# Graph message passing with edge MLP weights, scatter-add and row normalisation

A Trainium2 kernel in raw Bass, and a series of changes to it. Each change is traced through the code, then its result is given.

The kernel walks 98 units of four 128-edge tiles, with two buffer slots chosen by the parity of the unit. Pool gathers sender rows by indirect DMA and, `LAG` steps later, scatter-adds that unit's messages into two accumulators in DRAM, the first `LONE` units into `acc[1]` only. TensorE transposes, runs the edge MLP, sums edges with equal receivers and projects the messages; ScalarE evacuates PSUM and applies Silu; VectorE builds the receiver matrix, the scatter rows and the tensor products. Counting semaphores order each producer against its consumer and each reuse of a slot. When all scatters have landed, the accumulators are added chunk by chunk, each row is normalised, and the result is stored.

## The inputs

The reference program's inputs, by name, type and shape:

~~~text
x: float32 [50000, 128]
src: int32 [50000]
dst: int32 [50000]
edge_attr_3: float32 [50000, 3]
edge_weight: float32 [50000]
L0_gnn_W_up0: float32 [32, 32]
L0_gnn_W_up1: float32 [32, 32]
L0_gnn_mlp_w0: float32 [8, 64]
L0_gnn_mlp_b0: float32 [64]
L0_gnn_mlp_w1: float32 [64, 64]
L0_gnn_mlp_b1: float32 [64]
L0_gnn_mlp_w2: float32 [64, 128]
L0_gnn_mlp_b2: float32 [128]
L0_gnn_W_out0: float32 [64, 32]
L0_gnn_W_out1: float32 [64, 32]
~~~

## The kernel

This version passes the check below.

~~~python
from contextlib import ExitStack
import concourse.bass as bass
from concourse import mybir
from concourse.alu_op_type import AluOpType as ALU
F32 = mybir.dt.float32
I32 = mybir.dt.int32
ACT = mybir.ActivationFunctionType
AX_X = mybir.AxisListType.X
P = 128
N = 50000
E = 50000
D = 128
MUL = 32
NB = 8
HID = 64
AVG = 16.0
EPS = 1e-5
PITCH = -(-E // P)
LAST = E - (P - 1) * PITCH
G = 4
UNITS = -(-PITCH // G)
UNITS += UNITS % 2
TILES = UNITS * G
LAG = 3
LONE = 9
MIDW = 9 * MUL
ROWS = 13
CHUNK = P * ROWS
CHUNKS = N // CHUNK
REST = N - CHUNKS * CHUNK
ZCOLS = 2500
assert (LONE + LAG) % 2 == 0 and UNITS > LONE + LAG
assert N * D % (P * ZCOLS) == 0 and CHUNKS % 2 == 0 and REST <= P
def bass_gnn(nc, x, src, dst, edge_vec, edge_len, W_up0, W_up1, w0, b0, w1, b1, w2, b2, W_out0, W_out1, out):
    acc = [nc.dram_tensor(f"acc{m}", (N + P, D), F32, kind="Internal").ap() for m in range(2)]
    ctx = ExitStack()
    with ctx:
        def sb(name, shape, dt=F32):
            return ctx.enter_context(nc.sbuf_tensor(name, shape, dt))
        def psum(name, shape):
            return ctx.enter_context(nc.psum_tensor(name, shape, F32))
        def sem(name):
            return ctx.enter_context(nc.semaphore(name))
        ident = sb("ident", [P, P])
        earlier = sb("earlier", [P, P])
        dump_row = sb("dump_row", [P, TILES], I32)
        dump_rowf = sb("dump_rowf", [P, G])
        zeros = sb("zeros", [P, ZCOLS])
        centers = sb("centers", [P, NB])
        up_raw = sb("up_raw", [P, D])
        up = sb("up", [P, D])
        mlp0 = sb("mlp0", [G * NB, 2, 2 * HID])
        mlp1 = sb("mlp1", [2 * HID, 2 * HID])
        mlp2 = sb("mlp2", [2 * HID, 2, D])
        bias0 = sb("bias0", [2 * HID, 1])
        bias1 = sb("bias1", [2 * HID, 1])
        bias2 = sb("bias2", [P, D])
        out_raw = sb("out_raw", [P, 2, D])
        outw = sb("outw", [P, 2, D])
        src_all = sb("src_all", [P, TILES], I32)
        dst_int = sb("dst_int", [P, TILES], I32)
        dst_all = sb("dst_all", [P, TILES])
        index = sb("index", [P, UNITS + LAG, 2, G], I32)
        vec_all = sb("vec_all", [P, TILES, 3])
        vec_sq = sb("vec_sq", [P, TILES, 3])
        norm = sb("norm", [P, TILES])
        len_all = sb("len_all", [P, TILES])
        len_clip = sb("len_clip", [P, TILES])
        basis_all = sb("basis_all", [P, TILES, NB])
        index_now = sb("index_now", [P, 2, 2, G], I32)
        sender = sb("sender", [P, 2, G, D])
        basis = sb("basis", [P, 2, G * NB])
        dst_now = sb("dst_now", [P, 2, G])
        basisT = sb("basisT", [G * NB, 2, P])
        senderT = sb("senderT", [P, 2, G * P])
        hid0 = sb("hid0", [2 * HID, 2, 2 * P])
        hid1 = sb("hid1", [2 * HID, 2, 2 * P])
        same = sb("same", [P, 2, G, P])
        junk = sb("junk", [P, 2, G, P])
        count = sb("count", [P, 2, G])
        rowf = sb("rowf", [P, 2, G])
        wts = sb("wts", [P, 2, G, D])
        mid = sb("mid", [P, 2, G, MIDW])
        proj = sb("proj", [P, 2, G, 3 * MUL])
        dot = sb("dot", [P, 2, G, MUL])
        sumT = sb("sumT", [P, 2, G, 2, P])
        msg = sb("msg", [P, 2, G, D])
        part0 = sb("part0", [P, 2, ROWS, D])
        part1 = sb("part1", [P, 2, ROWS, D])
        total = sb("total", [P, 2, ROWS, D])
        normed = sb("normed", [P, 2, ROWS, D])
        stats = sb("stats", [P, 2, ROWS, 6])
        mean = sb("mean", [P, 2, ROWS])
        half_gap = sb("half_gap", [P, 2, ROWS])
        gap_sq = sb("gap_sq", [P, 2, ROWS])
        var = sb("var", [P, 2, ROWS])
        std = sb("std", [P, 2, ROWS])
        rstd = sb("rstd", [P, 2, ROWS])
        shift = sb("shift", [P, 2, ROWS])
        eps = sb("eps", [P, 1])
        ps_hid = psum("ps_hid", [P, 4, P])
        ps_sT = psum("ps_sT", [P, G * P])
        ps_up = psum("ps_up", [P, G, D])
        ps_wts = psum("ps_wts", [P, G, D])
        ps_dst = psum("ps_dst", [P, G, P])
        ps_sum = [psum(f"ps_sum{r}", [P, 2, 2, P]) for r in range(2)]
        ps_msg = psum("ps_msg", [P, G, D])
        cleared = sem("cleared")
        consts = sem("consts")
        loaded = sem("loaded")
        edges_in = sem("edges_in")
        acc_init = [sem(f"acc_init{m}") for m in range(2)]
        dve_pre = sem("dve_pre")
        act_pre = sem("act_pre")
        prepared = sem("prepared")
        weights = sem("weights")
        zeroed = sem("zeroed")
        index_in = sem("index_in")
        pool_staged = sem("pool_staged")
        pool_passed = sem("pool_passed")
        gathered = [sem(f"gathered{b}") for b in range(2)]
        basis_staged = sem("basis_staged")
        basisT_ps = sem("basisT_ps")
        senderT_ps = sem("senderT_ps")
        dst_ps = sem("dst_ps")
        basisT_ready = sem("basisT_ready")
        senderT_ready = sem("senderT_ready")
        hid0_ps = sem("hid0_ps")
        hid0_ready = sem("hid0_ready")
        hid1_ps = sem("hid1_ps")
        hid1_ready = sem("hid1_ready")
        up_ps = sem("up_ps")
        wts_ps = sem("wts_ps")
        same_ready = sem("same_ready")
        rows_ready = sem("rows_ready")
        dve_step = sem("dve_step")
        dve_step_dot = sem("dve_step_dot")
        wts_ready = sem("wts_ready")
        mid_ready = sem("mid_ready")
        sum_ps = [sem(f"sum_ps{r}") for r in range(2)]
        sum_ready = [sem(f"sum_ready{r}") for r in range(2)]
        msg_ps = sem("msg_ps")
        msg_ready = sem("msg_ready")
        scattered = [[sem(f"scattered{b}_{i}") for i in range(G)] for b in range(2)]
        parts_in = [sem(f"parts_in{b}") for b in range(2)]
        total_ready = sem("total_ready")
        stat_step = sem("stat_step")
        var_ready = sem("var_ready")
        std_ready = sem("std_ready")
        shift_ready = sem("shift_ready")
        normed_ready = sem("normed_ready")
        stored = [sem(f"stored{b}") for b in range(2)]
        block = ctx.enter_context(nc.Block())
        WEIGHT_DMAS = 1 + 3 + G + 2 + 2 + 4 + 1 + 4
        ACC_DMAS = [2, 1 + N * D // (P * ZCOLS)]
        SPANS = [(0, 112), (112, 15)]
        def column(v):
            return v.rearrange("(k a) -> k a", a=1)
        def wide(a, axis, n):
            a = a.unsqueeze(axis)
            shape = list(a.shape)
            shape[axis] = n
            return a.broadcast_to(shape)
        @block.sync
        def _(sp):
            sp.wait_ge(zeroed, 1)
            for m in range(2):
                sp.dma_start(acc[m][N:N + P, :], zeros[:, 0:D]).then_inc(acc_init[m], 16)
            for k in range(N * D // (P * ZCOLS)):
                rows = acc[1][0:N, :].rearrange("n d -> (n d)")[k * P * ZCOLS:(k + 1) * P * ZCOLS]
                sp.dma_start(rows.rearrange("(p f) -> p f", p=P), zeros[:, :]).then_inc(acc_init[1], 16)
            sp.dma_start(acc[0][0:N, :].rearrange("n d -> (n d)").rearrange("(p f) -> p f", p=P),
                         x.rearrange("n d -> (n d)").rearrange("(p f) -> p f", p=P)).then_inc(acc_init[0], 16)
            for i in range(2, G):
                for b in range(2):
                    sp.wait_ge(scattered[b][i], 8 * UNITS)
            def load(c, b, first):
                if not first:
                    sp.wait_ge(total_ready, c - 1)
                for part, a in ((part0, acc[0]), (part1, acc[1])):
                    sp.dma_start(part[:, b, :, :].rearrange("p r d -> p (r d)"),
                                 a[bass.ds(c * CHUNK, CHUNK), :].rearrange("(p r) d -> p (r d)", p=P)
                                 ).then_inc(parts_in[b], 16)
            def store(c, b):
                sp.wait_ge(normed_ready, c + 1)
                sp.dma_start(out[bass.ds(c * CHUNK, CHUNK), :].rearrange("(p r) d -> p (r d)", p=P),
                             normed[:, b, :, :].rearrange("p r d -> p (r d)")).then_inc(stored[b], 16)
            load(0, 0, True)
            load(1, 1, True)
            with sp.Fori(0, CHUNKS // 2 - 1) as i:
                for b in range(2):
                    load(2 * i + 2 + b, b, False)
                    store(2 * i + b, b)
            sp.wait_ge(total_ready, CHUNKS - 1)
            for part, a in ((part0, acc[0]), (part1, acc[1])):
                sp.dma_start(part[0:REST, 0, 0, :], a[CHUNKS * CHUNK:N, :]).then_inc(parts_in[0], 16)
            for b in range(2):
                store(CHUNKS - 2 + b, b)
            sp.wait_ge(normed_ready, CHUNKS + 1)
            sp.dma_start(out[CHUNKS * CHUNK:N, :], normed[0:REST, 0, 0, :]).then_inc(stored[0], 16)
            sp.wait_ge(stored[0], 16 * (CHUNKS // 2 + 1))
            sp.wait_ge(stored[1], 16 * (CHUNKS // 2))
        @block.gpsimd
        def _(pool):
            pool.memset(src_all[:, :], 0).then_inc(cleared, 1)
            pool.iota(dump_row[:, :], [[0, TILES]], base=N, channel_multiplier=1).then_inc(cleared, 1)
            pool.memset(len_all[:, :], 0.0).then_inc(cleared, 1)
            pool.memset(vec_all[:, :, :], 0.0).then_inc(cleared, 1)
            pool.wait_ge(cleared, 4)
            pool.tensor_copy(dst_int[:, :], dump_row[:, :]).then_inc(cleared, 1)
            for a in (up_raw[:, :], mlp0[:, :, :], mlp1[:, :], mlp2[:, :, :]):
                pool.memset(a, 0.0)
            pool.memset(out_raw[:, :, :], 0.0).then_inc(consts, 1)
            for k in range(NB):
                pool.memset(centers[:, k:k + 1], k / (NB - 1))
            pool.memset(ident[:, :], 0.0)
            pool.memset(eps[:, :], EPS)
            pool.memset(earlier[:, :], 1.0).then_inc(consts, 1)
            pool.wait_ge(consts, 2)
            pool.affine_select(out=ident[:, :], in_=ident[:, :], compare_op=ALU.not_equal, fill=1.0,
                               base=0, pattern=[[-1, P]], channel_multiplier=1).then_inc(consts, 1)
            pool.affine_select(out=earlier[:, :], in_=earlier[:, :], compare_op=ALU.is_gt, fill=0.0,
                               base=0, pattern=[[-1, P]], channel_multiplier=1).then_inc(consts, 1)
            def stage(s, b, gathers=True, scatters=True, reused=True):
                if reused:
                    pool.wait_ge(gathered[b], 8 * G * ((min(s, UNITS) if isinstance(s, int) else s) - b))
                if scatters:
                    pool.wait_ge(rows_ready, s - LAG + 1)
                first, last = (0 if gathers else 1), (2 if scatters else 1)
                pool.tensor_copy(index_now[:, b, first:last, :], index[:, bass.ds(s, 1), first:last, :]
                                 .rearrange("p s a i -> p (s a) i")).then_inc(pool_staged, 1)
            def step(s, b, gathers=True, scatters=True, reused=True, lone=False, begins=False, following=None):
                v, c = s - LAG, 1 - b
                pool.wait_ge(pool_staged, s + 1)
                if gathers and reused:
                    pool.wait_ge(senderT_ps, s - 1)
                if scatters:
                    pool.wait_ge(msg_ready, v + 1)
                pool.sem_inc(pool_passed, 1)
                for i in range(G):
                    if gathers:
                        pool.indirect_dma_start(sender[:, b, i, :], None, x,
                                                bass.IndirectOffsetOnAxis(ap=index_now[:, b, 0, i:i + 1], axis=0)
                                                ).then_inc(gathered[b], 16)
                    if scatters:
                        back = 1 if lone else 2
                        if i >= back:
                            pool.wait_ge(scattered[c][i - back], 8 * (v - c) + 16)
                            pool.sem_inc(pool_passed, 1)
                        elif not begins:
                            pool.wait_ge(scattered[b][G + i - back], 8 * (v - c) + 16 * c)
                            pool.sem_inc(pool_passed, 1)
                        m = 1 if lone else i % 2
                        pool.indirect_dma_start(acc[m], bass.IndirectOffsetOnAxis(ap=index_now[:, b, 1, i:i + 1],
                                                                                  axis=0),
                                                msg[:, c, i, :], None, compute_op=ALU.add
                                                ).then_inc(scattered[c][i], 16)
                    if i == 1 and following is not None:
                        stage(s + 1, 1 - b, **following)
            pool.wait_ge(index_in, 1)
            stage(0, 0, scatters=False, reused=False)
            for s in range(LAG):
                step(s, s % 2, scatters=False, reused=s >= 2,
                     following=dict(scatters=s + 1 >= LAG, reused=s + 1 >= 2))
            pool.wait_ge(acc_init[1], 16 * ACC_DMAS[1])
            step(LAG, LAG % 2, lone=True, begins=True, following={})
            with pool.Fori(2, (LONE + LAG) // 2) as j:
                for b in range(2):
                    step(2 * j + b, b, lone=True, following={})
            pool.wait_ge(acc_init[0], 16 * ACC_DMAS[0])
            with pool.Fori((LONE + LAG) // 2, UNITS // 2 - 1) as j:
                for b in range(2):
                    step(2 * j + b, b, following={})
            for s in range(UNITS - 2, UNITS + LAG):
                step(s, s % 2, gathers=s < UNITS,
                     following=dict(gathers=s + 1 < UNITS) if s + 1 < UNITS + LAG else None)
            def add(c, k, rows=ROWS, parts=P):
                b = k % 2
                pool.wait_ge(parts_in[b], c * 16 + 32 - 16 * b)
                if k >= 2:
                    pool.wait_ge(normed_ready, c - 1)
                pool.tensor_tensor(total[0:parts, b, 0:rows, :], part0[0:parts, b, 0:rows, :],
                                   part1[0:parts, b, 0:rows, :], ALU.add).then_inc(total_ready, 1)
            for c in range(2):
                add(c, c)
            with pool.Fori(1, CHUNKS // 2) as j:
                for k in range(2):
                    add(2 * j + k, 2 + k)
            add(CHUNKS, CHUNKS, 1, REST)
        @block.tensor
        def _(pe):
            pe.wait_ge(consts, 4)
            pe.wait_ge(weights, 5)
            pe.wait_ge(loaded, 16 * WEIGHT_DMAS)
            def turn(u, k):
                b = k % 2
                pe.wait_ge(basis_staged, u + 1)
                if k >= 1:
                    pe.wait_ge(hid1_ready, u)
                pe.transpose(ps_hid[0:G * NB, 2, :], basis[:, b, :], ident[:, :]).then_inc(basisT_ps, 1)
                if k >= 1:
                    pe.wait_ge(same_ready, u)
                for i in range(G):
                    mm = pe.transpose(ps_dst[:, i, :], dst_now[:, b, i:i + 1].broadcast_to([P, P]), ident[:, :])
                mm.then_inc(dst_ps, 1)
                pe.wait_ge(gathered[b], u * (16 * G // 2) + 16 * G - 16 * G * b // 2)
                if k >= 1:
                    pe.wait_ge(senderT_ready, u)
                for i in range(G):
                    mm = pe.transpose(ps_sT[:, P * i:P * (i + 1)], sender[:, b, i, :], ident[:, :])
                mm.then_inc(senderT_ps, 1)
            def hidden0(u, k):
                b = k % 2
                pe.wait_ge(basisT_ready, u + 1)
                for q in range(2):
                    mm = pe.matmul(ps_hid[:, q, :], mlp0[:, q, :], basisT[:, b, :], start=True, stop=True)
                mm.then_inc(hid0_ps, 1)
            def hidden1(u, k):
                pe.wait_ge(hid0_ready, u + 1)
                pe.matmul(ps_hid[:, 2:4, :], mlp1[:, :], hid0[:, k % 2, :], start=True, stop=True
                          ).then_inc(hid1_ps, 1)
            def project_up(u, k):
                b = k % 2
                pe.wait_ge(senderT_ready, u + 1)
                if k >= 1:
                    pe.wait_ge(mid_ready, u)
                for i in range(G):
                    mm = pe.matmul(ps_up[:, i, :], senderT[:, b, P * i:P * (i + 1)], up[:, :], start=True, stop=True)
                mm.then_inc(up_ps, 1)
            def radial(u, k):
                b = k % 2
                pe.wait_ge(hid1_ready, u + 1)
                for i in range(G):
                    mm = pe.matmul(ps_wts[:, i, :], hid1[:, b, P * (i // 2):P * (i // 2 + 1)], mlp2[:, i % 2, :],
                                   start=True, stop=True)
                mm.then_inc(wts_ps, 1)
            def sums(v, k, r):
                b = k % 2
                if r == 0:
                    pe.wait_ge(mid_ready, v + 1)
                if k >= 1:
                    pe.wait_ge(sum_ready[r], v)
                for i in range(2):
                    for h in range(2):
                        mm = pe.matmul(ps_sum[r][:, i, h, :], mid[:, b, 2 * r + i, P * h:P * (h + 1)],
                                       same[:, b, 2 * r + i, :], start=True, stop=True)
                mm.then_inc(sum_ps[r], 1)
            def project_out(v, k):
                b = k % 2
                if k >= 1:
                    pe.wait_ge(msg_ready, v)
                for i in range(G):
                    if i % 2 == 0:
                        pe.wait_ge(sum_ready[i // 2], v + 1)
                    for h in range(2):
                        mm = pe.matmul(ps_msg[:, i, :], sumT[:, b, i, h, :], outw[:, h, :],
                                       start=(h == 0), stop=(h == 1))
                mm.then_inc(msg_ps, 1)
            def unit(u, k, tail=False):
                if not tail:
                    turn(u, k)
                    hidden0(u, k)
                if k >= 1:
                    sums(u - 1, k - 1, 0)
                if not tail:
                    hidden1(u, k)
                if k >= 1:
                    sums(u - 1, k - 1, 1)
                    project_out(u - 1, k - 1)
                if not tail:
                    project_up(u, k)
                    radial(u, k)
            for u in range(2):
                unit(u, u)
            with pe.Fori(1, UNITS // 2) as j:
                for k in range(2):
                    unit(2 * j + k, 4 + k)
            unit(UNITS, UNITS, tail=True)
        @block.scalar
        def _(act):
            act.wait_ge(cleared, 5)
            for a, v, w in ((src_all, src, 1), (dst_int, dst, 1), (len_all, edge_len, 1), (vec_all, edge_vec, 3)):
                flat = v if w == 1 else v.rearrange("e c -> (e c)")
                to = a if w == 1 else a[:, :, :].rearrange("p t c -> p (t c)")
                for p0, n in SPANS:
                    act.dma_start(to[p0:p0 + n, 0:PITCH * w],
                                 flat[p0 * PITCH * w:(p0 + n) * PITCH * w].rearrange("(p t) -> p t", p=n)
                                 ).then_inc(edges_in, 16)
                act.dma_start(to[P - 1:P, 0:LAST * w],
                             flat[(P - 1) * PITCH * w:E * w].rearrange("(p t) -> p t", p=1)).then_inc(edges_in, 16)
            act.wait_ge(consts, 1)
            act.dma_start(up_raw[0:MUL, 0:MUL], W_up0).then_inc(loaded, 16)
            for c in range(3):
                rows = up_raw[MUL + c:MUL + c + 3 * (MUL - 1) + 1:3, MUL * (c + 1):MUL * (c + 2)]
                act.dma_start(rows, W_up1).then_inc(loaded, 16)
            for i in range(G):
                act.dma_start(mlp0[NB * i:NB * (i + 1), i // 2, HID * (i % 2):HID * (i % 2 + 1)], w0
                             ).then_inc(loaded, 16)
            for s in range(2):
                half = slice(HID * s, HID * (s + 1))
                act.dma_start(mlp1[half, half], w1).then_inc(loaded, 16)
                act.dma_start(mlp2[half, s, :], w2).then_inc(loaded, 16)
                act.dma_start(bias0[half, :], column(b0)).then_inc(loaded, 16)
                act.dma_start(bias1[half, :], column(b1)).then_inc(loaded, 16)
            act.dma_start(bias2[:, :], b2.partition_broadcast(P)).then_inc(loaded, 16)
            for h in range(2):
                for k in range(2):
                    w = W_out0 if h == 0 and k == 0 else W_out1
                    act.dma_start(out_raw[2 * MUL * k:2 * MUL * (k + 1), h, MUL * (2 * h + k):MUL * (2 * h + k + 1)], w
                                 ).then_inc(loaded, 16)
            act.wait_ge(dve_pre, 1)
            act.activation(norm[:, :], norm[:, :], ACT.Sqrt).then_inc(act_pre, 1)
            act.wait_ge(dve_pre, 4)
            act.activation(basis_all[:, :, :], basis_all[:, :, :], ACT.Square, scale=float(NB - 1)
                           ).then_inc(act_pre, 1)
            act.wait_ge(act_pre, 2)
            act.activation(basis_all[:, :, :], basis_all[:, :, :], ACT.Exp, scale=-0.5).then_inc(act_pre, 1)
            act.wait_ge(loaded, 16 * WEIGHT_DMAS)
            act.mul(up[:, :], up_raw[:, :], MUL ** -0.5).then_inc(weights, 1)
            by = 1.0 / (AVG * (2 * MUL) ** 0.5)
            for k in range(4):
                for h in range(2):
                    rows = slice(MUL * k, MUL * (k + 1))
                    y = 3 ** 0.5 if k == 2 or (k == 0 and h == 1) else 1.0
                    mm = act.mul(outw[rows, h, :], out_raw[rows, h, :], by * y)
                mm.then_inc(weights, 1)
            def stage(u, k):
                b = k % 2
                act.copy(basis[:, b, :].rearrange("p (i k) -> p i k", k=NB), basis_all[:, bass.ds(u * G, G), :])
                act.copy(dst_now[:, b, :], dst_all[:, bass.ds(u * G, G)]).then_inc(basis_staged, 1)
            def sums_out(v, k, r):
                b = k % 2
                act.wait_ge(sum_ps[r], v + 1)
                act.copy(sumT[:, b, 2 * r:2 * r + 2, :, :], ps_sum[r][:, :, :, :]).then_inc(sum_ready[r], 1)
            def msg_out(v, k):
                b = k % 2
                act.wait_ge(msg_ps, v + 1)
                if k >= 2:
                    for i in range(2, G):
                        act.wait_ge(scattered[b][i], 8 * (v - b))
                act.copy(msg[:, b, :, 0:MUL], ps_msg[:, :, 0:MUL])
                act.copy(msg[:, b, :, MUL:D].rearrange("p i (k c) -> p i c k", c=3),
                         ps_msg[:, :, MUL:D].rearrange("p i (c k) -> p i c k", c=3)).then_inc(msg_ready, 1)
            def unit(u, k, tail=False, last=False):
                b = k % 2
                if not tail:
                    act.wait_ge(basisT_ps, u + 1)
                    act.copy(basisT[:, b, :], ps_hid[0:G * NB, 2, :]).then_inc(basisT_ready, 1)
                    act.wait_ge(senderT_ps, u + 1)
                    act.copy(senderT[:, b, :], ps_sT[:, :]).then_inc(senderT_ready, 1)
                    if not last:
                        stage(u + 2, k)
                    act.wait_ge(hid0_ps, u + 1)
                    act.activation(hid0[:, b, :], ps_hid[:, 0:2, :].rearrange("p q e -> p (q e)"), ACT.Silu,
                                   bias=bias0[:, :]).then_inc(hid0_ready, 1)
                if k >= 1:
                    sums_out(u - 1, k - 1, 0)
                if not tail:
                    act.wait_ge(hid1_ps, u + 1)
                    act.activation(hid1[:, b, :], ps_hid[:, 2:4, :].rearrange("p q e -> p (q e)"), ACT.Silu,
                                   bias=bias1[:, :]).then_inc(hid1_ready, 1)
                if k >= 1:
                    sums_out(u - 1, k - 1, 1)
                    msg_out(u - 1, k - 1)
            act.wait_ge(prepared, 3)
            stage(0, 0)
            stage(1, 1)
            for u in range(2):
                unit(u, u)
            with act.Fori(1, UNITS // 2 - 1) as j:
                for k in range(2):
                    unit(2 * j + k, 4 + k)
            for u in range(UNITS - 2, UNITS):
                unit(u, u, last=True)
            unit(UNITS, UNITS, tail=True)
            def normalise(c, k, rows=ROWS, parts=P):
                b = k % 2
                act.wait_ge(var_ready, c + 1)
                act.activation(std[0:parts, b, 0:rows], var[0:parts, b, 0:rows], ACT.Sqrt, bias=eps[0:parts, :]
                               ).then_inc(std_ready, 1)
                act.wait_ge(shift_ready, c + 1)
                if k >= 2:
                    act.wait_ge(stored[b], c * 8 - 8 * b)
                for r in range(rows):
                    mm = act.activation(normed[0:parts, b, r, :], total[0:parts, b, r, :], ACT.Identity,
                                        scale=rstd[0:parts, b, r:r + 1], bias=shift[0:parts, b, r:r + 1])
                mm.then_inc(normed_ready, 1)
            for c in range(2):
                normalise(c, c)
            with act.Fori(1, CHUNKS // 2) as j:
                for k in range(2):
                    normalise(2 * j + k, 2 + k)
            normalise(CHUNKS, CHUNKS, 1, REST)
        @block.vector
        def _(dve):
            dve.memset(zeros[:, :], 0.0).then_inc(zeroed, 1)
            dve.wait_ge(edges_in, 16 * 12)
            dve.tensor_copy(index[:, 0:UNITS, 0, :], src_all[:, :].rearrange("p (s i) -> p s i", i=G)
                            ).then_inc(index_in, 1)
            dve.wait_ge(consts, 4)
            dve.tensor_tensor(vec_sq[:, :, :], vec_all[:, :, :], vec_all[:, :, :], ALU.mult).then_inc(prepared, 1)
            dve.wait_ge(prepared, 1)
            dve.tensor_reduce(norm[:, :], vec_sq[:, :, :], AX_X, ALU.add).then_inc(dve_pre, 1)
            dve.tensor_copy(dump_rowf[:, :], dump_row[:, 0:G]).then_inc(dve_pre, 1)
            dve.tensor_scalar(len_clip[:, :], len_all[:, :], 0.0, 1.0, ALU.max, ALU.min).then_inc(dve_pre, 1)
            dve.wait_ge(dve_pre, 3)
            dve.tensor_tensor(basis_all[:, :, :], wide(len_clip[:, :], 2, NB), wide(centers[:, :], 1, TILES),
                              ALU.subtract).then_inc(dve_pre, 1)
            dve.tensor_scalar(len_all[:, :], len_all[:, :], 1.0, NB ** 0.5, ALU.is_le, ALU.mult).then_inc(dve_pre, 1)
            dve.tensor_copy(dst_all[:, :], dst_int[:, :]).then_inc(prepared, 1)
            dve.wait_ge(act_pre, 1)
            dve.tensor_scalar(norm[:, :], norm[:, :], 1e-12, None, ALU.add).then_inc(dve_pre, 1)
            dve.wait_ge(dve_pre, 6)
            dve.reciprocal(norm[:, :], norm[:, :]).then_inc(dve_pre, 1)
            dve.wait_ge(dve_pre, 7)
            dve.tensor_tensor(vec_all[:, :, :], vec_all[:, :, :], wide(norm[:, :], 2, 3), ALU.mult
                              ).then_inc(dve_pre, 1)
            dve.wait_ge(act_pre, 3)
            dve.tensor_tensor(basis_all[:, :, :], basis_all[:, :, :], wide(len_all[:, :], 2, NB), ALU.mult
                              ).then_inc(prepared, 1)
            dve.wait_ge(dve_pre, 8)
            dve.wait_ge(loaded, 16 * WEIGHT_DMAS)
            def equal_receivers(u, k):
                b = k % 2
                dst_col = dst_all[:, bass.ds(u * G, G)]
                dve.wait_ge(dst_ps, u + 1)
                if k >= 2:
                    dve.wait_ge(sum_ps[1], u - 1)
                dve.tensor_tensor(same[:, b, :, :], ps_dst[:, :, :], wide(dst_col, 2, P), ALU.is_equal
                                  ).then_inc(same_ready, 1)
                dve.wait_ge(same_ready, u + 1)
                for i in range(G):
                    mm = dve.tensor_tensor_reduce(junk[:, b, i, :], same[:, b, i, :], earlier[:, :], 1.0, 0.0,
                                                  ALU.mult, ALU.add, count[:, b, i:i + 1])
                mm.then_inc(dve_step, 1)
                dve.tensor_tensor(rowf[:, b, :], dump_rowf[:, :], dst_col, ALU.subtract).then_inc(dve_step, 1)
                dve.wait_ge(dve_step, 5 * u + 2)
                dve.scalar_tensor_tensor(out=rowf[:, b, :], in0=count[:, b, :], scalar=1.0, in1=rowf[:, b, :],
                                         op0=ALU.min, op1=ALU.mult).then_inc(dve_step, 1)
                dve.wait_ge(dve_step, 5 * u + 3)
                dve.tensor_tensor(index[:, bass.ds(u + LAG, 1), 1, :].rearrange("p s i -> p (s i)"), rowf[:, b, :],
                                  dst_col, ALU.add).then_inc(rows_ready, 1)
            def products(u, k):
                b = k % 2
                y = vec_all[:, bass.ds(u * G, G), :]
                w, md = wts[:, b, :, :], mid[:, b, :, :]
                s, v = ps_up[:, :, 0:MUL], ps_up[:, :, MUL:D].rearrange("p i (c k) -> p i c k", c=3)
                pairs = md[:, :, 0:8 * MUL].rearrange("p i (c k) -> p i c k", c=4)
                pj = proj[:, b, :, :].rearrange("p i (c k) -> p i c k", c=3)
                dve.wait_ge(wts_ps, u + 1)
                dve.tensor_tensor(w, ps_wts[:, :, :], wide(bias2[:, :], 1, G), ALU.add).then_inc(wts_ready, 1)
                dve.wait_ge(up_ps, u + 1)
                dve.tensor_tensor(pj, v, wide(y, 3, MUL), ALU.mult).then_inc(dve_step, 1)
                dve.wait_ge(wts_ready, u + 1)
                dve.tensor_tensor(md[:, :, 0:MUL], w[:, :, 0:MUL], s, ALU.mult)
                dve.tensor_tensor(md[:, :, 8 * MUL:9 * MUL], w[:, :, MUL:2 * MUL], s, ALU.mult
                                  ).then_inc(dve_step, 1)
                dve.tensor_tensor(pairs[:, :, 1:4, MUL:2 * MUL], v, wide(w[:, :, 2 * MUL:3 * MUL], 2, 3), ALU.mult)
                dve.wait_ge(dve_step, 5 * u + 5)
                dve.tensor_reduce(dot[:, b, :, :], pj.rearrange("p i c k -> p i k c"), AX_X, ALU.add
                                  ).then_inc(dve_step_dot, 1)
                dve.tensor_tensor(pairs[:, :, 1:4, 0:MUL], wide(md[:, :, 8 * MUL:9 * MUL], 2, 3), wide(y, 3, MUL),
                                  ALU.mult)
                dve.wait_ge(dve_step_dot, u + 1)
                dve.tensor_tensor(md[:, :, MUL:2 * MUL], w[:, :, 3 * MUL:D], dot[:, b, :, :], ALU.mult
                                  ).then_inc(mid_ready, 1)
            def unit(u, k):
                equal_receivers(u, k)
                products(u, k)
            for u in range(2):
                unit(u, u)
            with dve.Fori(1, UNITS // 2) as j:
                for k in range(2):
                    unit(2 * j + k, 4 + k)
            def statistics(c, k, rows=ROWS, parts=P):
                b = k % 2
                dve.wait_ge(total_ready, c + 1)
                for r in range(rows):
                    mm = dve.bn_stats(stats[0:parts, b, r, :], total[0:parts, b, r, :])
                mm.then_inc(stat_step, 1)
                st = stats[0:parts, b, 0:rows, :]
                mn, hg, gs = (a[0:parts, b, 0:rows] for a in (mean, half_gap, gap_sq))
                vr, sd, rs, sh = (a[0:parts, b, 0:rows] for a in (var, std, rstd, shift))
                dve.wait_ge(stat_step, 5 * c + 1)
                dve.tensor_tensor(mn, st[:, :, 1], st[:, :, 4], ALU.add)
                dve.tensor_tensor(vr, st[:, :, 2], st[:, :, 5], ALU.add)
                dve.tensor_tensor(hg, st[:, :, 1], st[:, :, 4], ALU.subtract).then_inc(stat_step, 1)
                dve.wait_ge(stat_step, 5 * c + 2)
                dve.tensor_scalar(mn, mn, 0.5, None, ALU.mult)
                dve.scalar_tensor_tensor(out=gs, in0=hg, scalar=0.25, in1=hg, op0=ALU.mult, op1=ALU.mult
                                         ).then_inc(stat_step, 1)
                dve.wait_ge(stat_step, 5 * c + 3)
                dve.scalar_tensor_tensor(out=vr, in0=vr, scalar=1.0 / D, in1=gs, op0=ALU.mult, op1=ALU.add
                                         ).then_inc(var_ready, 1)
                dve.wait_ge(std_ready, c + 1)
                if k >= 2:
                    dve.wait_ge(normed_ready, c - 1)
                dve.reciprocal(rs, sd).then_inc(stat_step, 1)
                dve.wait_ge(stat_step, 5 * c + 4)
                dve.scalar_tensor_tensor(out=sh, in0=mn, scalar=-1.0, in1=rs, op0=ALU.mult, op1=ALU.mult
                                         ).then_inc(shift_ready, 1)
                dve.nop().then_inc(stat_step, 1)
            for c in range(2):
                statistics(c, c)
            with dve.Fori(1, CHUNKS // 2) as j:
                for k in range(2):
                    statistics(2 * j + k, 2 + k)
            statistics(CHUNKS, CHUNKS, 1, REST)
_INS = ['x', 'src', 'dst', 'edge_attr_3', 'edge_weight', 'L0_gnn_W_up0', 'L0_gnn_W_up1', 'L0_gnn_mlp_w0',
        'L0_gnn_mlp_b0', 'L0_gnn_mlp_w1', 'L0_gnn_mlp_b1', 'L0_gnn_mlp_w2', 'L0_gnn_mlp_b2', 'L0_gnn_W_out0',
        'L0_gnn_W_out1']
def kernel(**inputs):
    import numpy as _np
    import concourse.bacc as _bacc
    from concourse import mybir as _mybir
    from concourse.bass_utils import run_bass_kernel_spmd as _run
    nc = _bacc.Bacc("TRN2", target_bir_lowering=False, num_devices=1)
    arrays, args = {}, []
    for name in _INS:
        a = _np.ascontiguousarray(inputs[name])
        arrays[f"in_{name}_dram"] = a
        args.append(nc.dram_tensor(f"in_{name}_dram", a.shape, _mybir.dt.from_np(a.dtype), kind="ExternalInput").ap())
    args.append(nc.dram_tensor("out_0_dram", (N, D), F32, kind="ExternalOutput").ap())
    bass_gnn(nc, *args)
    r = _run(nc, [arrays], core_ids=[0])
    return r.results[0]["out_0_dram"]
~~~

## The check

Each version is built for the chip and then run in the instruction-level simulator with its race detector on. The run must end, and the outputs must be finite and agree with the reference within bounds. A version can fail by a data race (a PSUM bank conflict among them), a semaphore race, a deadlock, NaN or inf, wrong values, a read of memory that it has not written, or a refusal by the build. The simulator fills memory that was never written with NaN and refuses most reads of bytes that still belong to an earlier tile.

## Change 1, to the kernel above

~~~diff
--- before.py
+++ after.py
@@ -21,8 +21,8 @@
 UNITS = -(-PITCH // G)
 UNITS += UNITS % 2
 TILES = UNITS * G
-LAG = 3
-LONE = 9
+LAG = 4
+LONE = 10
 MIDW = 9 * MUL
 ROWS = 13
 CHUNK = P * ROWS
~~~

The change raises `LAG` from 3 to 4 and `LONE` from 9 to 10, so each unit's scatter is issued four steps after its gather, with one more unit in the lone phase. Two things are to be checked: whether the slot `c` in `step` is the `msg` slot that `msg_out` filled for unit `v`, and whether `step(LAG, ...)` and the `Fori` after it run every step exactly once.

`msg_out(v, k)` writes `msg[:, b, ...]` with `b = k % 2`, and each call passes a `k` of the same parity as `v`, so unit `v` lies in slot `v % 2`. In `step`, `b` is `s % 2` and `v, c = s - LAG, 1 - b`. With `LAG` 4, `v` has the parity of `s`, so its messages lie in slot `b` and `c` is the other slot.

The first scatter stands in `step(LAG, LAG % 2, ...)`, where `s` is 4, `v` 0 and `c` 1. It waits for `msg_ready` 1, posted when slot 0 is filled, and for `senderT_ps` 3, which TensorE posts in `turn` of unit 2, ahead of `project_out` for unit 1. Slot 1 is first written by `msg_out` for unit 1, behind that `project_out`. No wait covers it, so the DMA reads `msg[:, 1, 0, :]` unwritten.

`pool.Fori(2, (LONE + LAG) // 2)` starts with `step(4, 0)`, so step 4 is issued twice. This second fault stands later on the Pool queue; the wrong slot is met first.

Verdict: it reads memory that it has not written, or goes out of bounds.

Result: the version read memory that it had not written, or went out of bounds.

~~~text
RuntimeError: Attempt to read data for sbuf tensor msg (id: 49) accessed memory that's uninitialized
~~~

## Change 2, to the kernel above

This one passes the check and is taken as given; a later change starts from it.

~~~diff
--- before.py
+++ after.py
@@ -248,7 +248,7 @@
                             pool.wait_ge(scattered[c][i - back], 8 * (v - c) + 16)
                             pool.sem_inc(pool_passed, 1)
                         elif not begins:
-                            pool.wait_ge(scattered[b][G + i - back], 8 * (v - c) + 16 * c)
+                            pool.wait_ge(scattered[1 - c][G + i - back], 8 * (v - c) + 16 * c)
                             pool.sem_inc(pool_passed, 1)
                         m = 1 if lone else i % 2
                         pool.indirect_dma_start(acc[m], bass.IndirectOffsetOnAxis(ap=index_now[:, b, 1, i:i + 1],
~~~

## Change 3, to the kernel above

~~~diff
--- before.py
+++ after.py
@@ -453,13 +453,12 @@
                     act.wait_ge(hid0_ps, u + 1)
                     act.activation(hid0[:, b, :], ps_hid[:, 0:2, :].rearrange("p q e -> p (q e)"), ACT.Silu,
                                    bias=bias0[:, :]).then_inc(hid0_ready, 1)
-                if k >= 1:
-                    sums_out(u - 1, k - 1, 0)
                 if not tail:
                     act.wait_ge(hid1_ps, u + 1)
                     act.activation(hid1[:, b, :], ps_hid[:, 2:4, :].rearrange("p q e -> p (q e)"), ACT.Silu,
                                    bias=bias1[:, :]).then_inc(hid1_ready, 1)
                 if k >= 1:
+                    sums_out(u - 1, k - 1, 0)
                     sums_out(u - 1, k - 1, 1)
                     msg_out(u - 1, k - 1)
             act.wait_ge(prepared, 3)
~~~

The change moves the ScalarE call `sums_out(u - 1, k - 1, 0)` from before the `hid1` activation to after it, next to the call for the other half. Two things are to be checked: whether TensorE can reach the increment of `hid1_ps` for unit `u` without `sum_ready[0]` from that call, and whether `ps_sum[0]` and `sumT` keep their contents until their readers are done.

TensorE's `unit` runs `turn`, `hidden0`, `sums(u - 1, k - 1, 0)` and then `hidden1`. That `sums` waits for `mid_ready` at `u`, from VectorE's unit `u - 1`, and for `sum_ready[0]` at `u - 1`, which ScalarE posted in its unit `u - 1`. `hidden1` waits for `hid0_ready` at `u + 1`, from the activation that still stands ahead of the `hid1_ps` wait. The moved call's own count, `sum_ready[0]` at `u`, is first needed in `project_out(u - 1, k - 1)`, behind `hidden1`. So `hid1_ps` reaches `u + 1` without it.

`ps_sum[0]` is next written by `sums` for unit `u`, which waits for `sum_ready[0]` at `u`, the moved copy's increment. The copy fills the `sumT` slot last used by unit `u - 3`. ScalarE has already passed `act.wait_ge(msg_ps, v + 1)` for that unit, posted by the last matmul of its `project_out`; the Trainium skill's page "TensorE: Matmul & The Clock Gate" states that matmuls complete in program order. Both buffers keep their contents until they are read.

Verdict: it passes the check.

Result: the version passed the check.

## Change 4, on top of change 2

~~~diff
--- before.py
+++ after.py
@@ -21,16 +21,17 @@
 UNITS = -(-PITCH // G)
 UNITS += UNITS % 2
 TILES = UNITS * G
-LAG = 3
-LONE = 9
+LAG = 4
+LONE = 10
 MIDW = 9 * MUL
 ROWS = 13
 CHUNK = P * ROWS
 CHUNKS = N // CHUNK
 REST = N - CHUNKS * CHUNK
 ZCOLS = 2500
-assert (LONE + LAG) % 2 == 0 and UNITS > LONE + LAG
-assert N * D % (P * ZCOLS) == 0 and CHUNKS % 2 == 0 and REST <= P
+PIECES = N * D // (P * ZCOLS)
+assert LONE % 2 == 0 and LAG % 2 == 0 and UNITS > LONE + LAG
+assert N * D % (P * ZCOLS) == 0 and PIECES % 2 == 0 and CHUNKS % 2 == 0 and REST <= P
 def bass_gnn(nc, x, src, dst, edge_vec, edge_len, W_up0, W_up1, w0, b0, w1, b1, w2, b2, W_out0, W_out1, out):
     acc = [nc.dram_tensor(f"acc{m}", (N + P, D), F32, kind="Internal").ap() for m in range(2)]
     ctx = ExitStack()
@@ -55,8 +56,8 @@
         bias0 = sb("bias0", [2 * HID, 1])
         bias1 = sb("bias1", [2 * HID, 1])
         bias2 = sb("bias2", [P, D])
-        out_raw = sb("out_raw", [P, 2, D])
-        outw = sb("outw", [P, 2, D])
+        out_raw = sb("out_raw", [P, 2, 2 * MUL])
+        outw = sb("outw", [P, 2, 2 * MUL])
         src_all = sb("src_all", [P, TILES], I32)
         dst_int = sb("dst_int", [P, TILES], I32)
         dst_all = sb("dst_all", [P, TILES])
@@ -109,7 +110,8 @@
         consts = sem("consts")
         loaded = sem("loaded")
         edges_in = sem("edges_in")
-        acc_init = [sem(f"acc_init{m}") for m in range(2)]
+        acc_init = [[sem(f"acc_init{m}_{k}") for k in range(2)] for m in range(2)]
+        spare_rows = sem("spare_rows")
         dve_pre = sem("dve_pre")
         act_pre = sem("act_pre")
         prepared = sem("prepared")
@@ -152,7 +154,6 @@
         stored = [sem(f"stored{b}") for b in range(2)]
         block = ctx.enter_context(nc.Block())
         WEIGHT_DMAS = 1 + 3 + G + 2 + 2 + 4 + 1 + 4
-        ACC_DMAS = [2, 1 + N * D // (P * ZCOLS)]
         SPANS = [(0, 112), (112, 15)]
         def column(v):
             return v.rearrange("(k a) -> k a", a=1)
@@ -165,12 +166,17 @@
         def _(sp):
             sp.wait_ge(zeroed, 1)
             for m in range(2):
-                sp.dma_start(acc[m][N:N + P, :], zeros[:, 0:D]).then_inc(acc_init[m], 16)
-            for k in range(N * D // (P * ZCOLS)):
-                rows = acc[1][0:N, :].rearrange("n d -> (n d)")[k * P * ZCOLS:(k + 1) * P * ZCOLS]
-                sp.dma_start(rows.rearrange("(p f) -> p f", p=P), zeros[:, :]).then_inc(acc_init[1], 16)
-            sp.dma_start(acc[0][0:N, :].rearrange("n d -> (n d)").rearrange("(p f) -> p f", p=P),
-                         x.rearrange("n d -> (n d)").rearrange("(p f) -> p f", p=P)).then_inc(acc_init[0], 16)
+                sp.dma_start(acc[m][N:N + P, :], zeros[:, 0:D]).then_inc(spare_rows, 16)
+            for m in (1, 0):
+                whole = acc[m][0:N, :].rearrange("n d -> (n d)")
+                for k in range(PIECES):
+                    piece = slice(k * P * ZCOLS, (k + 1) * P * ZCOLS)
+                    source = zeros[:, :] if m == 1 else x.rearrange("n d -> (n d)")[piece].rearrange(
+                        "(p f) -> p f", p=P)
+                    if k >= 2:
+                        sp.wait_ge(acc_init[m][k % 2], 16 * (k // 2))
+                    sp.dma_start(whole[piece].rearrange("(p f) -> p f", p=P), source
+                                 ).then_inc(acc_init[m][k % 2], 16)
             for i in range(2, G):
                 for b in range(2):
                     sp.wait_ge(scattered[b][i], 8 * UNITS)
@@ -230,7 +236,7 @@
                 pool.tensor_copy(index_now[:, b, first:last, :], index[:, bass.ds(s, 1), first:last, :]
                                  .rearrange("p s a i -> p (s a) i")).then_inc(pool_staged, 1)
             def step(s, b, gathers=True, scatters=True, reused=True, lone=False, begins=False, following=None):
-                v, c = s - LAG, 1 - b
+                v, c = s - LAG, (b + LAG) % 2
                 pool.wait_ge(pool_staged, s + 1)
                 if gathers and reused:
                     pool.wait_ge(senderT_ps, s - 1)
@@ -262,12 +268,16 @@
             for s in range(LAG):
                 step(s, s % 2, scatters=False, reused=s >= 2,
                      following=dict(scatters=s + 1 >= LAG, reused=s + 1 >= 2))
-            pool.wait_ge(acc_init[1], 16 * ACC_DMAS[1])
-            step(LAG, LAG % 2, lone=True, begins=True, following={})
-            with pool.Fori(2, (LONE + LAG) // 2) as j:
+            for k in range(2):
+                pool.wait_ge(acc_init[1][k], 16 * PIECES // 2)
+            pool.wait_ge(spare_rows, 32)
+            step(LAG, 0, lone=True, begins=True, following={})
+            step(LAG + 1, 1, lone=True, following={})
+            with pool.Fori(LAG // 2 + 1, (LONE + LAG) // 2) as j:
                 for b in range(2):
                     step(2 * j + b, b, lone=True, following={})
-            pool.wait_ge(acc_init[0], 16 * ACC_DMAS[0])
+            for k in range(2):
+                pool.wait_ge(acc_init[0][k], 16 * PIECES // 2)
             with pool.Fori((LONE + LAG) // 2, UNITS // 2 - 1) as j:
                 for b in range(2):
                     step(2 * j + b, b, following={})
@@ -353,23 +363,22 @@
                     if i % 2 == 0:
                         pe.wait_ge(sum_ready[i // 2], v + 1)
                     for h in range(2):
-                        mm = pe.matmul(ps_msg[:, i, :], sumT[:, b, i, h, :], outw[:, h, :],
-                                       start=(h == 0), stop=(h == 1))
+                        mm = pe.matmul(ps_msg[:, i, 2 * MUL * h:2 * MUL * (h + 1)], sumT[:, b, i, h, :],
+                                       outw[:, h, :], start=True, stop=True)
                 mm.then_inc(msg_ps, 1)
             def unit(u, k, tail=False):
                 if not tail:
                     turn(u, k)
                     hidden0(u, k)
+                    project_up(u, k)
+                    hidden1(u, k)
                 if k >= 1:
                     sums(u - 1, k - 1, 0)
                 if not tail:
-                    hidden1(u, k)
+                    radial(u, k)
                 if k >= 1:
                     sums(u - 1, k - 1, 1)
                     project_out(u - 1, k - 1)
-                if not tail:
-                    project_up(u, k)
-                    radial(u, k)
             for u in range(2):
                 unit(u, u)
             with pe.Fori(1, UNITS // 2) as j:
@@ -406,7 +415,7 @@
             for h in range(2):
                 for k in range(2):
                     w = W_out0 if h == 0 and k == 0 else W_out1
-                    act.dma_start(out_raw[2 * MUL * k:2 * MUL * (k + 1), h, MUL * (2 * h + k):MUL * (2 * h + k + 1)], w
+                    act.dma_start(out_raw[2 * MUL * k:2 * MUL * (k + 1), h, MUL * k:MUL * (k + 1)], w
                                  ).then_inc(loaded, 16)
             act.wait_ge(dve_pre, 1)
             act.activation(norm[:, :], norm[:, :], ACT.Sqrt).then_inc(act_pre, 1)
~~~

The change sets `LAG` to 4 and `LONE` to 10, derives `c` from `LAG`, splits accumulator initialisation over more semaphores, halves `outw`, and moves `project_up` and `radial` earlier on TensorE. Two things are to be checked: whether `c` and `scattered[1 - c]` name the slots of units `v` and `v - 1` in every step, and whether the new TensorE order leaves every wait satisfiable and every PSUM buffer read before reuse.

`c` is `(b + LAG) % 2`, which with `LAG` 4 is `b`, the parity of `v = s - 4` and the slot `msg_out` fills. Steps 4 and 5 stand alone, the loops run 6 to 13 and 14 to 95, and the tail 96 to 101. Row `scattered[1 - c]` belongs to unit `v - 1`: for even `v` it has counted `v / 2` units, `8 * v`; for odd `v`, `(v + 1) / 2` units, `8 * (v - 1) + 16`. Both equal the threshold. Each `acc_init` semaphore counts 10 pieces, the awaited 160.

ScalarE posts `hid0_ready` before it waits for `sum_ps[0]`, so `hidden1` runs; `sums` half 0 then releases `sums_out`, after which the `hid1` activation releases `radial`. `project_up` waits for `mid_ready` at `u`, posted after VectorE's reads of `ps_up` and `ps_wts` for unit `u - 1`, and precedes `radial`. `sums` waits for `sum_ready[r]`, `project_out` for `msg_ready`. The two halves of `outw` fill separate 64-column ranges of `ps_msg`, exactly the columns that held nonzero weights, so nothing needs accumulating.

Verdict: it passes the check.

Result: the version passed the check.

## Change 5, on top of change 4

~~~diff
--- before.py
+++ after.py
@@ -30,7 +30,7 @@
 REST = N - CHUNKS * CHUNK
 ZCOLS = 2500
 PIECES = N * D // (P * ZCOLS)
-assert LONE % 2 == 0 and LAG % 2 == 0 and UNITS > LONE + LAG
+assert (LONE + LAG) % 2 == 0 and UNITS > LONE + LAG
 assert N * D % (P * ZCOLS) == 0 and PIECES % 2 == 0 and CHUNKS % 2 == 0 and REST <= P
 def bass_gnn(nc, x, src, dst, edge_vec, edge_len, W_up0, W_up1, w0, b0, w1, b1, w2, b2, W_out0, W_out1, out):
     acc = [nc.dram_tensor(f"acc{m}", (N + P, D), F32, kind="Internal").ap() for m in range(2)]
@@ -271,9 +271,8 @@
             for k in range(2):
                 pool.wait_ge(acc_init[1][k], 16 * PIECES // 2)
             pool.wait_ge(spare_rows, 32)
-            step(LAG, 0, lone=True, begins=True, following={})
-            step(LAG + 1, 1, lone=True, following={})
-            with pool.Fori(LAG // 2 + 1, (LONE + LAG) // 2) as j:
+            step(LAG, LAG % 2, lone=True, begins=True, following={})
+            with pool.Fori(2, (LONE + LAG) // 2) as j:
                 for b in range(2):
                     step(2 * j + b, b, lone=True, following={})
             for k in range(2):
@@ -462,13 +461,12 @@
                     act.wait_ge(hid0_ps, u + 1)
                     act.activation(hid0[:, b, :], ps_hid[:, 0:2, :].rearrange("p q e -> p (q e)"), ACT.Silu,
                                    bias=bias0[:, :]).then_inc(hid0_ready, 1)
-                if k >= 1:
-                    sums_out(u - 1, k - 1, 0)
                 if not tail:
                     act.wait_ge(hid1_ps, u + 1)
                     act.activation(hid1[:, b, :], ps_hid[:, 2:4, :].rearrange("p q e -> p (q e)"), ACT.Silu,
                                    bias=bias1[:, :]).then_inc(hid1_ready, 1)
                 if k >= 1:
+                    sums_out(u - 1, k - 1, 0)
                     sums_out(u - 1, k - 1, 1)
                     msg_out(u - 1, k - 1)
             act.wait_ge(prepared, 3)
~~~

The change relaxes the assertion on `LAG` and `LONE`, replaces the two separate lone steps by one followed by a `Fori` from 2, and moves `sums_out(u - 1, k - 1, 0)` after the `hid1` activation. Two things are to be checked: whether TensorE can increment `hid1_ps` for unit `u` without that call's `sum_ready[0]`, and whether `step(LAG, ...)` and the `Fori` run every lone step exactly once.

`hidden1(u, k)` follows `turn`, `hidden0` and `project_up`, and its own wait is `hid0_ready` at `u + 1`, posted by the ScalarE activation ahead of the `hid1_ps` wait. The moved call's `sum_ready[0]` at `u` is first needed in `project_out`, later in the unit. `hid1_ps` reaches `u + 1` without it.

`LAG` is 4, so `step(LAG, LAG % 2, ...)` is step 4 in slot 0, and `pool.Fori(2, (LONE + LAG) // 2)` opens with `j` 2, which calls `step(4, 0)` again. The first run waits for `senderT_ps` 3, posted in `turn` of unit 2, and gathers unit 4 into `sender[:, 0]`. `gathered[0]` then reaches 3 × 64 = 192, the count `turn` of unit 4 awaits, so TensorE may transpose the slot. The second run repeats the wait for 3, already met, and its first gather overwrites `sender[:, 0, 0, :]` unordered against unit 4's transposes: a data race.

The repeat also scatters `msg` slot 0 to unit 0's rows again, which spoils the sums, but within the step that gather is issued first.

Verdict: it fails with a data race.

Result: the version failed with a data race.

~~~text
RaceCondition: Single-core race (core 0)
WRITE(sender) without proper synchronization with prior op READ(sender) which is PE instruction #134, but this WRITE is only synchronized with PE instructions through #65. The current op is SDMA packets on SWDGE queue 0 (qPoolDynamic) engines 0,1,2,3,4,5,6,7,8,9,10,11,12,13,14,15 (#24 on engine 0).
Prior Instruction I-892 :  PE Matmult wait:S[senderT_ready]>=R[PE_tmp_874] out=[dt.float32@ps_sT_set:[[512, 128], [1, 128]]] in=[dt.float32@ident_set:[[128, 128], [1, 128]], dt.float32@sender_set:[[1024, 128], [1, 128]]] start_tensor_calc=True stop_tensor_calc=True is_transpose=True tile_size=(128, 128) tile_position=(0, 0) 
[cut]
~~~

## Change 6, on top of change 4

~~~diff
--- before.py
+++ after.py
@@ -462,13 +462,12 @@
                     act.wait_ge(hid0_ps, u + 1)
                     act.activation(hid0[:, b, :], ps_hid[:, 0:2, :].rearrange("p q e -> p (q e)"), ACT.Silu,
                                    bias=bias0[:, :]).then_inc(hid0_ready, 1)
-                if k >= 1:
-                    sums_out(u - 1, k - 1, 0)
                 if not tail:
                     act.wait_ge(hid1_ps, u + 1)
                     act.activation(hid1[:, b, :], ps_hid[:, 2:4, :].rearrange("p q e -> p (q e)"), ACT.Silu,
                                    bias=bias1[:, :]).then_inc(hid1_ready, 1)
                 if k >= 1:
+                    sums_out(u - 1, k - 1, 0)
                     sums_out(u - 1, k - 1, 1)
                     msg_out(u - 1, k - 1)
             act.wait_ge(prepared, 3)
~~~

The change moves the ScalarE call `sums_out(u - 1, k - 1, 0)` to after the `hid1` activation, directly before the call for the other half. Two things are to be checked: whether `sums` overwrites `ps_sum[0]` only after the moved copy has read it, and whether TensorE, in its order `hidden1`, `sums`, `radial`, can increment `hid1_ps` for unit `u` without that call's `sum_ready[0]`.

`sums(u - 1, k - 1, 0)` fills `ps_sum[0]` and raises `sum_ps[0]` to `u`, the count the moved `sums_out` waits for. The next writer of that buffer is `sums` for unit `u`, in TensorE's following unit, behind `pe.wait_ge(sum_ready[r], v)`, which there means `sum_ready[0]` at `u`. Only the moved copy, on its completion, brings the semaphore to that count, so the buffer is overwritten after it has been read.

`hidden1(u, k)` precedes `sums` and waits for `hid0_ready` at `u + 1`, which ScalarE posts directly before its `hid1_ps` wait. `hid1_ps` thus rises while `sum_ready[0]` is still at `u - 1`. `sums` half 0 asks for exactly `u - 1`, and `radial` asks for `hid1_ready` at `u + 1`, which ScalarE now posts without first waiting for `sum_ps[0]`. `sums` half 1 asks for `sum_ready[1]` at `u - 1`, posted in ScalarE's unit `u - 1`. In this unit `project_out` alone waits for `sum_ready[0]` at `u`, and the copy that posts it needs `sum_ps[0]` at `u`, raised earlier in TensorE's unit. No circle forms.

Verdict: it passes the check.

Result: the version passed the check.
